# A change to a kernel

A Trainium2 kernel in Tile for eight cores. Each change is traced through the code before it is run; then its result is given, and at the end why.

## The inputs

From the reference program:

~~~python
kernel_name = 'mk_xattn_seq_d2_seqx_r4_e4fad8'
~~~

The reference program's inputs, by name, type and shape, before any split over the cores:

~~~text
x: bfloat16 [4, 512, 320]
ctx_2048: bfloat16 [4, 512, 512]
fside_S_0: bfloat16 [512]
L0_xattn_Wq: bfloat16 [320, 320]
L0_xattn_Wk: bfloat16 [320, 512]
L0_xattn_Wv: bfloat16 [320, 512]
L0_xattn_Wk_ip: bfloat16 [320, 512]
L0_xattn_Wv_ip: bfloat16 [320, 512]
L0_xattn_Wo: bfloat16 [320, 320]
L0_xattn_bo: bfloat16 [320]
L1_xattn_W_q: bfloat16 [320, 320]
L1_xattn_W_k: bfloat16 [512, 320]
L1_xattn_W_v: bfloat16 [512, 320]
L1_xattn_W_k_ip: bfloat16 [512, 320]
L1_xattn_W_v_ip: bfloat16 [512, 320]
L1_xattn_W_out: bfloat16 [320, 320]
L1_xattn_b_out: bfloat16 [320]
~~~

## The kernel

This version passes the check below.

~~~python
from concourse import mybir
import concourse.bass as bass
from concourse.libnrt import PhysicalAddress, logical_to_physical_core_id
from concourse.kernels.custom_comms.operand import get_peer_info
BF = mybir.dt.bfloat16
F32 = mybir.dt.float32
AF = mybir.ActivationFunctionType
ALU = mybir.AluOpType
AX = mybir.AxisListType
H, D, C, CC, S, L = 20, 16, 320, 512, 256, 512
TXT = 77
Z_LO, Z_HI = 1e-6, 1e14
G0 = (0, 128, 192)
def input_shard_spec():
    return {
        "x": (("core_a", "core_b"), "hbm", None),
        "ctx_2048": (("core_a", "core_b"), None, None),
        "fside_S_0": ("hbm",),
    }
class K:
    def __init__(self, tc, ins, outs):
        self.tc, self.nc, self.ins, self.outs = tc, tc.nc, ins, outs
        self._ev = 0
        self.fillers = []
    def ev(self, out, in_):
        self._ev += 1
        if self._ev % 2:
            self.nc.vector.tensor_copy(out, in_)
        else:
            self.nc.scalar.copy(out, in_)
    def rsqrt(self, a):
        self.nc.scalar.activation(a, a, AF.Ln)
        self.nc.scalar.activation(a, a, AF.Exp, scale=-0.5)
    def mmt(self, shape, dt=F32):
        return self.ps_mm.tile(shape, dt, name="mm", tag="mm")
    def t(self, shape, name, dt=BF):
        return self.cp.tile(shape, dt, name=name)
    def fill(self, n=1):
        for _ in range(n):
            if self.fillers:
                self.fillers.pop(0)()
    def load(self):
        nc, ins, t = self.nc, self.ins, self.t
        self.x = t([128, 2, 320], "x")
        self.ET = t([128, 4, 512], "ET")
        self.WkT, self.WkiT, self.WvT, self.WviT = (t([128, 4, 320], n) for n in ("WkT", "WkiT", "WvT", "WviT"))
        def rows(eng, name, w):
            a = t([64, 5, w], name)
            eng.dma_start(out=a[:], in_=ins[name].rearrange("(c p) e -> p c e", p=64))
            return a
        def crows(eng, name):
            a = t([128, 3, 320], name)
            src = ins[name]
            nc.gpsimd.memset(a[0:64, 2, :], 0.0)
            eng.dma_start(out=a[:, 0:2, :], in_=src[0:256, :].rearrange("(c p) e -> p c e", p=128))
            eng.dma_start(out=a[64:128, 2, :], in_=src[256:320, :])
            return a
        def erows(eng, name, w):
            a = t([128, 4, w], name)
            eng.dma_start(out=a[:, :, 0:320], in_=ins[name].rearrange("(c p) e -> p c e", p=128))
            return a
        sy, sc = nc.sync, nc.scalar
        sc.dma_start(out=self.x[:], in_=ins["x"][0].rearrange("(c p) e -> p c e", p=128))
        self.Wq = rows(sc, "L0_xattn_Wq", 320)
        sy.dma_start_transpose(out=self.ET[:], in_=ins["ctx_2048"][0])
        sy.dma_start_transpose(out=self.WkiT[:], in_=ins["L0_xattn_Wk_ip"][:, :])
        sy.dma_start_transpose(out=self.WkT[:], in_=ins["L0_xattn_Wk"][:, :])
        sy.dma_start_transpose(out=self.WviT[:], in_=ins["L0_xattn_Wv_ip"][:, :])
        sy.dma_start_transpose(out=self.WvT[:], in_=ins["L0_xattn_Wv"][:, :])
        self.WoT = t([128, 3, 320], "WoT")
        sy.dma_start_transpose(out=self.WoT[:, 0:2], in_=ins["L0_xattn_Wo"][:, 0:256])
        sy.dma_start_transpose(out=self.WoT[:, 2:3], in_=ins["L0_xattn_Wo"][:, 192:320])
        self.Wk1 = erows(sy, "L1_xattn_W_k", 320)
        self.Wq1 = crows(sy, "L1_xattn_W_q")
        self.Wv1 = erows(sy, "L1_xattn_W_v", 324)
        self.Wki1 = erows(sy, "L1_xattn_W_k_ip", 320)
        self.Wvi1 = erows(sy, "L1_xattn_W_v_ip", 320)
        self.Wo1 = crows(sy, "L1_xattn_W_out")
        self.bo = t([128, 3], "bo")
        self.brow = t([128, 320], "brow")
        nc.gpsimd.memset(self.brow[:], 0.0)
        self.fs = t([128, 2], "fs")
        sy.dma_start(out=self.bo[:, 0:2], in_=ins["L0_xattn_bo"][0:256].rearrange("(c p) -> p c", p=128))
        sy.dma_start(out=self.bo[:, 2:3], in_=ins["L0_xattn_bo"][192:320].rearrange("(c p) -> p c", p=128))
        sy.dma_start(out=self.brow[0:1, :], in_=ins["L0_xattn_bo"][:].unsqueeze(0))
        sy.dma_start(out=self.brow[1:2, :], in_=ins["L1_xattn_b_out"][:].unsqueeze(0))
        sy.dma_start(out=self.fs[:], in_=ins["fside_S_0"][:].rearrange("(c p) -> p c", p=128))
    def warm(self, n):
        junk = self.ps_pv.tile([128, 512], F32, name="pv", tag="pv")
        for _ in range(n):
            self.nc.tensor.matmul(junk[:], self.ones[:, 0:128], self.ones[:], start=True, stop=True)
    def consts(self):
        nc, cp = self.nc, self.cp
        g = nc.gpsimd
        self.id = cp.tile([128, 128], BF, name="ident")
        self.ones = ones = cp.tile([128, 512], BF, name="ones")
        nc.vector.memset(ones[:], 1.0)
        g.affine_select(out=self.id[:], in_=ones[:, 0:128], pattern=[[-1, 128]], compare_op=ALU.is_equal,
                        fill=0.0, base=0, channel_multiplier=1)
        self.warm(9)
        bd = cp.tile([128, 3, 20], BF, name="bd")
        bd0 = cp.tile([128, 3, 20], BF, name="bd0")
        for k in range(3):
            g.affine_select(out=bd0[:, k], in_=ones[:, 0:20], pattern=[[-16, 20]], compare_op=ALU.is_ge,
                            fill=0.0, base=G0[k], channel_multiplier=1)
            g.affine_select(out=bd[:, k], in_=bd0[:, k], pattern=[[16, 20]], compare_op=ALU.is_ge,
                            fill=0.0, base=15 - G0[k], channel_multiplier=-1)
        g.memset(bd[0:64, 2], 0.0)
        self.bd = bd
        self.par = cp.tile([128, 2], F32, name="par")
        bv = bd[:, 0, 0:8].rearrange("p (a b) -> p b a", b=2)
        nc.vector.reduce_sum(self.par[:], bv, axis=AX.X)
        self.mt = cp.tile([128, 2], F32, name="mt")
        onef = cp.tile([128, 1], F32, name="onef")
        nc.vector.memset(onef[:], 1.0)
        g.affine_select(out=self.mt[:, 0:1], in_=onef[:], pattern=[[0, 1]], compare_op=ALU.is_ge,
                        fill=0.0, base=TXT - 1, channel_multiplier=-1)
        g.affine_select(out=self.mt[:, 1:2], in_=onef[:], pattern=[[0, 1]], compare_op=ALU.is_ge,
                        fill=0.0, base=-TXT, channel_multiplier=1)
        self.m508 = cp.tile([128, 1], F32, name="m508")
        g.affine_select(out=self.m508[:], in_=onef[:], pattern=[[0, 1]], compare_op=ALU.is_ge,
                        fill=0.0, base=123, channel_multiplier=-1)
        t = self.t
        self.ETz = t([128, 4, 512], "ETz")
        self.ETi = t([128, 4, 4], "ETi")
        self.xT = t([128, 2, 3, 128], "xT")
        self.WqT = t([128, 3, 320], "WqT")
        self.kT0 = t([128, 2, 3, 256], "kT0")
        self.own = t([128, 2248], "own")
        self.full = t([128, 2, 2248], "full")
        self.kT1 = self.full[:, :, 0:768].rearrange("p h (g k) -> p h g k", g=3)
        self.kT1o = self.own[:, 0:768].rearrange("p (g k) -> p g k", g=3)
        self.U = self.full[:, :, 768:1408].rearrange("p h (b k) -> p h b k", b=5)
        self.Uo = self.own[:, 768:1408].rearrange("p (b k) -> p b k", b=5)
        self.V1 = self.full[:, :, 1408:2248].rearrange("p h (c a d) -> p h c a d", c=2, a=20)
        self.V1o = self.own[:, 1408:2248].rearrange("p (c a d) -> p c a d", c=2, a=20)
        self.ETzo = t([128, 4, 256], "ETzo")
        self.ETk = t([128, 4, 128], "ETk")
        self.m1 = t([128, 4], "m1", F32)
        self.kT0s = t([128, 2, 3, 256], "kT0s")
        self.kT1s = t([128, 2, 3, 256], "kT1s")
        self.qbd0 = t([128, 2, 2, 3, 128], "qbd0")
        self.qbd1 = t([128, 2, 2, 3, 128], "qbd1")
        self.qbd0s = t([128, 2, 2, 3, 128], "qbd0s")
        self.qbd1s = t([128, 2, 2, 3, 128], "qbd1s")
        self.qT1 = t([128, 2, 3, 128], "qT1")
        self.V00 = t([128, 20, 34], "V00")
        self.V0 = t([128, 3, 20, 17], "V0")
        self.attn0 = t([128, 2, 320], "attn0")
        self.attn1 = t([128, 2, 320], "attn1")
        self.aT0 = t([128, 2, 3, 128], "aT0")
        self.aT1 = t([128, 2, 3, 128], "aT1")
        self.x1T = t([128, 2, 3, 128], "x1T")
        self.prob = t([128, 2, 128], "prob")
        g.memset(self.prob[:], 0.0)
        self.pT = t([128, 2, 128], "pT")
        self.o = [t([128, 320], f"o{k}") for k in range(2)]
        self.every = [t([128, 8, 320], f"every{k}") for k in range(2)]
        self.counts = t([128, 8, 24], "counts")
        self.okb = t([128, 24], "okb")
        g.memset(self.okb[:], 0.0)
        self.okt = t([128, 100], "okt", F32)
        self.flag = t([1, 1], "flag", mybir.dt.int32)
        self.rz0 = t([128, 2, 20, 2], "rz0", F32)
        self.raw = t([128, 2, 20, 22], "raw", F32)
        self.ipS = t([128, 2, 80], "ipS", F32)
        self.ripn = t([128, 4], "ripn", F32)
        self.En = t([128, 4, 4], "En")
        self.kib = t([128, 3, 20, 4], "kib")
        self.vib = t([128, 3, 20, 4], "vib")
        self.VW = t([128, 320], "VW")
        g.memset(self.VW[:], 0.0)
        nc.vector.memset(self.WqT[0:64, 2], 0.0)
        g.memset(self.V0[:, :, :, 16], 1.0)
        for k in range(2):
            g.tensor_copy(self.V00[:, :, 17 * k + 16], self.mt[:, k:k + 1].to_broadcast([128, 20]))
        g.memset(self.m1[:, 0:3], 1.0)
        g.tensor_copy(self.m1[:, 3:4], self.m508[:])
    def wqT(self):
        nc = self.nc
        p = [self.mmt([128, 2, 320], BF), self.mmt([128, 320], BF)]
        for c in range(3):
            for r in range(5):
                o = (p[1] if c == 2 else p[0][:, c])[:, r * 64:(r + 1) * 64]
                nc.tensor.transpose(o, self.Wq[:, r, G0[c]:G0[c] + 128], self.id[0:64, 0:64])
        nc.vector.tensor_copy(self.WqT[:, 0:2], p[0][:])
        nc.scalar.copy(self.WqT[64:128, 2], p[1][64:128])
    def rowsT(self, src, o, eng):
        nc = self.nc
        p = self.mmt([128, 3, 128], BF)
        for g in range(3):
            nc.tensor.transpose(p[:, g, :], src[:, G0[g]:G0[g] + 128], self.id[:])
        eng(o, p[:])
    def q_proj(self, W, xT, qbd, qs, qT=None):
        nc = self.nc
        p = self.mmt([128, 3, 128])
        for g in range(3):
            for kc in range(3):
                nc.tensor.matmul(p[:, g], W[:, kc, G0[g]:G0[g] + 128], xT[:, kc], start=kc == 0, stop=kc == 2)
        pf = p[:].rearrange("p g s -> p (g s)")
        nc.vector.tensor_tensor(qbd.rearrange("p h g s -> p h (g s)"), pf.unsqueeze(1).to_broadcast([128, 2, 384]),
                                self.par[:].unsqueeze(2).to_broadcast([128, 2, 384]), op=ALU.mult)
        self.swap(qs, qbd)
        if qT is not None:
            nc.scalar.copy(qT, p[:])
    def k0(self, g):
        nc = self.nc
        p = self.mmt([128, 512])
        def part(W, lo, hi):
            for ec in range(4):
                nc.tensor.matmul(p[:, lo:hi], W[:, ec, G0[g]:G0[g] + 128], self.ET[:, ec, lo:hi], start=ec == 0, stop=ec == 3)
        part(self.WkiT, TXT, 512)
        def text():
            part(self.WkT, 0, TXT)
            nc.vector.tensor_copy(self.kT0[:, :, g], p[:].rearrange("p (h k) -> p h k", h=2))
            self.swap(self.kT0s[:, :, g], self.kT0[:, :, g])
        return text
    def k1(self):
        nc = self.nc
        for g in range(3):
            p = self.mmt([128, 256])
            for ec in range(4):
                nc.tensor.matmul(p[:], self.Wk1[:, ec, G0[g]:G0[g] + 128], self.ETzo[:, ec, :], start=ec == 0, stop=ec == 3)
            nc.vector.tensor_copy(self.kT1o[:, g], p[:])
    def v0(self, c, k):
        nc = self.nc
        p = self.mmt([128, 320])
        W = self.WviT if k else self.WvT
        for ec in range(4):
            nc.tensor.matmul(p[:], self.ET[:, ec, c * 128:(c + 1) * 128], W[:, ec, :], start=ec == 0, stop=ec == 3)
        pv = p[:].rearrange("p (h d) -> p h d", d=16)
        if c == 0:
            nc.vector.tensor_scalar(self.V00[:, :, 17 * k:17 * k + 16], pv, self.mt[:, k:k + 1], None, op0=ALU.mult)
        else:
            nc.vector.tensor_copy(self.V0[:, c - 1, :, 0:16], pv)
    def ip_tokens(self):
        nc, cp = self.nc, self.cp
        sq, sql, sqf = self.t([128, 4, 4], "sq"), self.t([128, 4, 4], "sql"), self.t([128, 4, 4], "sqf", F32)
        nc.vector.tensor_mul(sqf[:], self.ETi[:], self.ETi[:])
        nc.vector.tensor_copy(sq[:], sqf[:])
        nc.vector.tensor_sub(sql[:], sqf[:], sq[:])
        pn = self.mmt([128, 4])
        for k in range(8):
            nc.tensor.matmul(pn[:], self.ones[:, 0:128], (sq if k < 4 else sql)[:, k % 4, :], start=k == 0, stop=k == 7)
        nc.vector.tensor_scalar(self.ripn[:], pn[:], 1e-24, None, op0=ALU.max)
        self.rsqrt(self.ripn[:])
        nc.vector.tensor_scalar(self.ripn[:], self.ripn[:], 0.5, None, op0=ALU.mult)
    def gram(self):
        nc, o = self.nc, self.ETzo
        p = self.mmt([128, 4, 128])
        for ec in range(4):
            nc.tensor.matmul(p[:, 0:2].rearrange("p b k -> p (b k)"), o[:, ec, 0:128], o[:, ec, :], start=ec == 0, stop=ec == 3)
        for ec in range(4):
            nc.tensor.matmul(p[:, 2], o[:, ec, 128:256], o[:, ec, 128:256], start=ec == 0, stop=ec == 3)
        q = self.mmt([128, 2, 128])
        for ec in range(4):
            nc.tensor.matmul(q[:].rearrange("p b k -> p (b k)"), self.ETk[:, ec, :], self.ETz[:, ec, 256:512], start=ec == 0, stop=ec == 3)
        nc.vector.tensor_copy(self.Uo[:, 0:3:2], p[:, 0:3:2])
        nc.vector.tensor_scalar(self.Uo[:, 1], p[:, 1], 2.0, None, op0=ALU.mult)
        nc.vector.tensor_scalar(self.Uo[:, 3:5], q[:], 2.0, None, op0=ALU.mult)
    def ublk(self, k, m):
        if m < 2:
            return self.U[:, 0, k + m]
        if k >= 2:
            return self.U[:, 1, k + m - 4]
        return self.U[:, k, m + 1]
    def v1(self, c):
        nc = self.nc
        p = self.mmt([128, 324])
        for ec in range(4):
            nc.tensor.matmul(p[:], self.ETzo[:, ec, c * 128:(c + 1) * 128], self.Wv1[:, ec, :], start=ec == 0, stop=ec == 3)
        nc.vector.tensor_copy(self.V1o[:, c, :, 0:16], p[:, 0:320].rearrange("p (h d) -> p h d", d=16))
        nc.vector.tensor_tensor(self.En[:, c], p[:, 320:324], self.ripn[:], op=ALU.mult)
        nc.gpsimd.tensor_copy(self.V1o[:, c, :, 17:21], self.En[:, c].unsqueeze(1).to_broadcast([128, 20, 4]))
    def pair(self):
        tc = self.tc
        with tc.collective(replica_groups=[list(range(8))], shared_outs=[self.full[:]], sems=1, alternate_barrier_sems=True) as cc:
            recv = cc.sems[0]
            for arm in tc.SwitchCoreId([mybir.EngineType.Pool], n=128):
                r = arm.logical % 8
                core = lambda k: PhysicalAddress.from_phys(logical_to_physical_core_id(arm.logical - r + k))
                inc = 0
                for k in (r ^ 1, r):
                    to = get_peer_info(arm.pa, core(k))
                    cc.remote_dma(self.full[:, r % 2, :], self.own[:], remote_sem=recv, pid=to.peer_pid,
                                  routing_id=to.peer_routing_id, dma_engine_mask=to.peer_dma_mask)
                    inc += bin(get_peer_info(core(k), arm.pa).peer_dma_mask).count("1")
                cc.wait_inc(recv, inc, acquire=[self.full[:]])
        self.swap(self.kT1s[:], self.kT1)
    def ib(self, W, o):
        nc = self.nc
        p = self.mmt([128, 3, 4])
        for g in range(3):
            for ec in range(4):
                nc.tensor.matmul(p[:, g], W[:, ec, G0[g]:G0[g] + 128], self.ETi[:, ec, :], start=ec == 0, stop=ec == 3)
        nc.vector.tensor_tensor(o[:], p[:].unsqueeze(2).to_broadcast([128, 3, 20, 4]),
                                self.bd[:].unsqueeze(3).to_broadcast([128, 3, 20, 4]), op=ALU.mult)
    def vw(self):
        nc = self.nc
        p = self.mmt([128, 320])
        for g in range(3):
            nc.tensor.matmul(p[0:80], self.vib[:, g].rearrange("p h n -> p (h n)"), self.Wo1[:, g, :], start=g == 0, stop=g == 2)
        nc.vector.tensor_copy(self.VW[0:80], p[0:80])
    def swap(self, o, a):
        self.nc.sync.dma_start(out=o[0:64], in_=a[64:128])
        self.nc.sync.dma_start(out=o[64:128], in_=a[0:64])
    def scores(self, st, n, kT, qbd, sw=None, guard=None):
        nc = self.nc
        P = self.wp.tile([128, 2, 2, 2, 256], BF, name="P", tag="P", bufs=9)
        mk = lambda: self.ps_sc.tile([128, 2, 2, 256], F32, name="sc", tag="sc")
        def mm(sc, c2, c, i):
            pr = 2 * n + i
            g, j = (pr // 4, pr % 4) if pr < 8 else (2, pr - 6)
            k, q = kT, qbd
            if sw is not None and c2:
                (k, q), j = sw, (j + 2) % 4
            k0 = (c2 * 2 + c) * 128
            nc.tensor.matmul(sc[:, i, c], k[32 * j:32 * j + 32, c2, g, c * 128:c * 128 + 128],
                             q[32 * j:32 * j + 32, st, :, g, :], start=True, stop=guard is None, tile_position=(32 * j, 0))
            if guard is not None:
                nc.tensor.matmul(sc[:, i, c], guard[0][:, k0:k0 + 128], guard[1][:, 2 * pr:2 * pr + 2, :], start=False, stop=True)
        if sw is None:
            for c2 in range(2):
                sc = mk()
                for c in range(2):
                    for i in range(2):
                        mm(sc, c2, c, i)
                nc.scalar.activation(P[:, c2], sc[:], AF.Exp, scale=0.25)
        else:
            sc = [mk(), mk()]
            for c in range(2):
                for c2 in range(2):
                    for i in range(2):
                        mm(sc[c2], c2, c, i)
            for c2 in range(2):
                nc.scalar.activation(P[:, c2], sc[c2][:], AF.Exp, scale=0.25)
        return P
    def pv0(self, st, n, P):
        nc = self.nc
        pv = self.ps_pv.tile([128, 4, 34], F32, name="pv", tag="pv")
        first = True
        for i in range(4):
            h = 4 * n + i
            for c in range(4):
                rhs = self.V00[:, h, :] if c == 0 else self.V0[:, c - 1, h, :]
                o = pv[:, i, :] if c == 0 else pv[:, i, 17:34]
                nc.tensor.matmul(o, P[:, c // 2, i // 2, c % 2, (i % 2) * 128:(i % 2) * 128 + 128], rhs, start=first, stop=(c == 3), skip_group_check=True)
                first = False
        r0 = self.wp.tile([128, 4, 34], F32, name="r0", tag="r0")
        nc.vector.tensor_copy(r0[:], pv[:])
        pvv = r0[:].rearrange("p i (t d) -> p i t d", t=2)
        rz = self.rz0[:, st, 4 * n:4 * n + 4, :]
        nc.vector.reciprocal(rz, pvv[:, :, :, 16])
        tm = self.wp.tile([128, 4, 2, 16], F32, name="tm", tag="tm")
        nc.gpsimd.tensor_tensor(tm[:], pvv[:, :, :, 0:16], rz.unsqueeze(3).to_broadcast([128, 4, 2, 16]), op=ALU.mult)
        av = self.attn0[:, st].rearrange("p (h d) -> p h d", d=16)[:, 4 * n:4 * n + 4, :]
        nc.gpsimd.tensor_add(av, tm[:, :, 0, :], tm[:, :, 1, :])
    def mid_t(self, st):
        self.rowsT(self.attn0[:, st], self.aT0[:, st], self.nc.scalar.copy)
    def mid_a(self, st):
        nc = self.nc
        p = self.mmt([128, 3, 128])
        for g in range(3):
            for kc in range(3):
                nc.tensor.matmul(p[:, g], self.WoT[:, kc, G0[g]:G0[g] + 128], self.aT0[:, st, kc, :], start=kc == 0, stop=kc == 2)
        for g in range(3):
            nc.vector.scalar_tensor_tensor(self.x1T[:, st, g], p[:, g], self.bo[:, g:g + 1], self.xT[:, st, g], op0=ALU.add, op1=ALU.add)
    def mid_b(self, st):
        self.q_proj(self.Wq1, self.x1T[:, st], self.qbd1[:, st], self.qbd1s[:, st], self.qT1[:, st])
    def mid_c(self, st):
        nc = self.nc
        p = self.mmt([128, 3, 32])
        for g in range(3):
            nh = (8, 8, 4)[g]
            nc.tensor.matmul(p[:, g, 0:nh * 4], self.qT1[:, st, g, :],
                             self.kib[:, g, 8 * g:8 * g + nh, :].rearrange("p h n -> p (h n)"), start=True, stop=True)
        nc.vector.tensor_scalar(self.ipS[:, st], p[:].rearrange("p g n -> p (g n)")[:, 0:80], 0.25, None, op0=ALU.mult)
    def ym(self, m, P, z):
        nc = self.nc
        y = self.mmt([128, 512])
        for k in range(m + 1):
            nc.tensor.matmul(y[:], self.ublk(k, m), P[:, k // 2, :, k % 2, :], start=k == 0, stop=k == m)
        nc.vector.tensor_tensor(z[:, m].rearrange("p (i s) -> p i s", i=2), y[:].rearrange("p (i s) -> p i s", i=2), P[:, m // 2, :, m % 2, :], op=ALU.mult)
    def pv1(self, n, P):
        nc = self.nc
        pv = self.ps_pv.tile([128, 4, 22], F32, name="pv", tag="pv")
        first = True
        for i in range(4):
            for c in range(4):
                nc.tensor.matmul(pv[:, i, 0:21], P[:, c // 2, i // 2, c % 2, (i % 2) * 128:(i % 2) * 128 + 128], self.V1[:, c // 2, c % 2, 4 * n + i, :],
                                 start=first, stop=(c == 3), skip_group_check=True)
                first = False
        return pv
    def zadd(self, z, zp, a, b, k):
        self.nc.gpsimd.tensor_add(zp[:, k], z[:, a], z[:, b])
    def zsum(self, st, n, z, pv):
        nc = self.nc
        nz = z.shape[1]
        for i in range(4):
            for c in range(nz):
                nc.tensor.matmul(pv[:, i, 21:22], z[:, c, i * 128:(i + 1) * 128], self.ones[:, 0:1],
                                 start=False, stop=(c == nz - 1), skip_group_check=True)
        if nz < 4:
            nc.vector.tensor_copy(self.raw[:, st, 4 * n:4 * n + 4, :], pv[:])
    def chain(self, st, h0, h1, last=None):
        nc, wp = self.nc, self.wp
        nh = h1 - h0
        r = self.raw[:, st, h0:h1, :]
        t = lambda shape, name: wp.tile(shape, F32, name=name, tag=name + str(nh))
        rz, zf, n2, f = t([128, nh], "rz1"), t([128, nh], "zf"), t([128, nh], "n2"), t([128, nh, 4], "f")
        mx, sm = t([128, nh], "mx"), t([128, nh], "sm")
        bc = lambda a, n: a.unsqueeze(2).to_broadcast([128, nh, n])
        def s0():
            nc.vector.reciprocal(rz[:], r[:, :, 16])
            nc.vector.scalar_tensor_tensor(zf[:], r[:, :, 16], 1e-24, r[:, :, 16], op0=ALU.mult, op1=ALU.mult)
            at = self.attn1[:, st].rearrange("p (h d) -> p h d", d=16)[:, h0:h1, :]
            nc.vector.tensor_tensor(at, r[:, :, 0:16], bc(rz[:], 16), op=ALU.mult)
        def s1():
            nr = nh if last is None else nh - 4
            nc.vector.tensor_tensor(n2[:, 0:nr], r[:, 0:nr, 21], zf[:, 0:nr], op=ALU.max)
            if last is None:
                self.rsqrt(n2[:])
        def s1b():
            nc.vector.tensor_tensor(n2[:, nh - 4:nh], last, zf[:, nh - 4:nh], op=ALU.max)
            self.rsqrt(n2[:])
        def s2():
            nc.vector.tensor_tensor(f[:], r[:, :, 17:21], bc(n2[:], 4), op=ALU.mult)
            ips = self.ipS[:, st].rearrange("p (h n) -> p h n", n=4)[:, h0:h1, :]
            nc.vector.tensor_tensor(f[:], f[:], ips, op=ALU.add)
            nc.vector.reduce_max(mx[:], f[:], axis=AX.X)
            nc.vector.tensor_tensor(f[:], f[:], bc(mx[:], 4), op=ALU.subtract)
            nc.scalar.activation(f[:], f[:], AF.Exp)
        def s3():
            nc.vector.reduce_sum(sm[:], f[:], axis=AX.X)
            nc.vector.reciprocal(sm[:], sm[:])
            pr = self.prob[:, st, 0:80].rearrange("p (h n) -> p h n", n=4)[:, h0:h1, :]
            nc.vector.scalar_tensor_tensor(pr, f[:], self.fs[:, st:st + 1], bc(sm[:], 4), op0=ALU.mult, op1=ALU.mult)
        return [s0, s1, s2, s3] if last is None else [s0, s1, s1b, s2, s3]
    def final_t(self, st):
        nc = self.nc
        self.rowsT(self.attn1[:, st], self.aT1[:, st], nc.scalar.copy)
    def final_p(self, st):
        nc = self.nc
        p = self.mmt([128, 128], BF)
        nc.tensor.transpose(p[:], self.prob[:, st, :], self.id[:])
        nc.scalar.copy(self.pT[:, st], p[:])
    def final_o(self, st):
        nc = self.nc
        self.po = [self.mmt([128, 160]) for _ in range(2)]
        for k, p in enumerate(self.po):
            cs = slice(160 * k, 160 * k + 160)
            nc.tensor.matmul(p[:], self.id[:], self.x[:, st, cs], start=True, stop=False)
            nc.tensor.matmul(p[:], self.ones[:, 0:128], self.brow[:, cs], start=False, stop=False)
            for aT, W in ((self.aT0, self.WoT), (self.aT1, self.Wo1)):
                for kc in range(3):
                    nc.tensor.matmul(p[:], aT[:, st, kc, :], W[:, kc, cs], start=False, stop=False)
    def final(self, st):
        nc = self.nc
        for k, p in enumerate(self.po):
            cs = slice(160 * k, 160 * k + 160)
            nc.tensor.matmul(p[:], self.pT[:, st], self.VW[:, cs], start=False, stop=True)
            (nc.scalar.copy if k else nc.vector.tensor_copy)(self.o[st][:, cs], p[:])
    def store(self, st, every):
        nc = self.nc
        ov = self.outs[0].rearrange("b (h s p) c -> p (b h) s c", h=2, s=2)
        for k in range(4):
            eng = (nc.sync, nc.scalar)[k % 2] if st else nc.sync
            eng.dma_start(out=ov[:, 2 * k:2 * k + 2, st], in_=every[:, 2 * k:2 * k + 2, 0:320])
    def gather(self, st):
        tc = self.tc
        every = self.every[st]
        outs = [every[:]] + ([self.counts[:]] if st else [])
        with tc.collective(replica_groups=[list(range(8))], shared_outs=outs, sems=1 + st, alternate_barrier_sems=True) as cc:
            recv = cc.sems[0]
            if st:
                inc = cc.remote_dma_broadcast_einops(self.counts[:], self.okb[:], remote_sem=cc.sems[1], repeat="R p f -> S p R f")
                cc.wait_inc(cc.sems[1], inc, acquire=[self.counts[:]])
            for arm in tc.SwitchCoreId([mybir.EngineType.Pool], n=128):
                r = arm.logical % 8
                core = lambda k: PhysicalAddress.from_phys(logical_to_physical_core_id(arm.logical - r + k))
                to = get_peer_info(arm.pa, core(0))
                cc.remote_dma(every[:, r, :], self.o[st][:], remote_sem=recv, pid=to.peer_pid, routing_id=to.peer_routing_id, dma_engine_mask=to.peer_dma_mask)
                if r == 0:
                    inc = sum(bin(get_peer_info(core(k), core(0)).peer_dma_mask).count("1") for k in range(8))
                    cc.wait_inc(recv, inc, acquire=[every[:]])
        self.store(st, every)
    def exchange(self, st):
        tc = self.tc
        every = self.every[st]
        with tc.collective(replica_groups=[list(range(8))], shared_outs=[every[:]], sems=1) as cc:
            (recv,) = cc.sems
            inc = cc.remote_dma_broadcast_einops(every[:], self.o[st][:], remote_sem=recv, repeat="R p f -> S p R f")
            cc.wait_inc(recv, inc, acquire=[every[:]])
        self.store(st, every)
    def check(self, z, ok, n, a, b):
        g = self.nc.gpsimd
        lo = self.wp.tile([128, n], F32, name="lo", tag=f"lo{n}")
        hi = self.wp.tile([128, n], F32, name="hi", tag=f"hi{n}")
        g.tensor_scalar(lo[:], z, a, None, op0=ALU.is_ge)
        g.tensor_scalar(hi[:], z, b, None, op0=ALU.is_le)
        g.tensor_tensor(ok, lo[:], hi[:], op=ALU.mult)
    def check0(self, st):
        self.check(self.rz0[:, st].rearrange("p h t -> p (h t)"), self.okt[:, 40 * st:40 * st + 40], 40, 1.0 / Z_HI, 1.0 / Z_LO)
    def check1(self, st):
        self.check(self.raw[:, st, :, 16], self.okb[:, 4:24] if st else self.okt[:, 80:100], 20, Z_LO, Z_HI)
    def check_sum(self):
        s = self.t([128, 1], "oksum", F32)
        self.nc.vector.reduce_sum(s[:], self.okt[:], axis=AX.X)
        self.nc.vector.tensor_copy(self.okb[:, 0:1], s[:])
    def verdict(self):
        nc = self.nc
        s = self.t([128, 1], "okall", F32)
        sb = self.t([128, 2], "okallb")
        nc.vector.reduce_sum(s[:], self.counts[:].rearrange("p r k -> p (r k)"), axis=AX.X)
        nc.vector.tensor_scalar(s[:], s[:], 960.0, None, op0=ALU.is_equal)
        nc.vector.tensor_copy(sb[:], s[:].to_broadcast([128, 2]))
        p = self.mmt([1, 2])
        nc.tensor.matmul(p[:], self.ones[:, 0:1], sb[:], start=True, stop=True)
        nc.vector.tensor_scalar(self.flag[:], p[:, 0:1], 127.5, None, op0=ALU.is_lt)
    def guard_rows(self, st, kT, qbd, split, kill):
        nc, cp = self.nc, self.cp
        mx = self.wp.tile([128, 20, 2], F32, name="gmx", tag="gmx", bufs=1)
        for h in range(20):
            pr, hh = h // 2, h % 2
            g, j = (pr // 4, pr % 4) if pr < 8 else (2, pr - 6)
            p = self.mmt([128, 512])
            nc.tensor.matmul(p[:], qbd[32 * j:32 * j + 32, st, hh, g, :], kT[32 * j:32 * j + 32, :, g, :],
                             start=True, stop=True, tile_position=(32 * j, 0))
            nc.vector.reduce_max(mx[:, h, 0:1], p[:, 0:split], axis=AX.X)
            nc.vector.reduce_max(mx[:, h, 1:2], p[:, split:512], axis=AX.X)
        m4 = self.wp.tile([128, 20, 4], BF, name="gm4", tag="gm4", bufs=1)
        nc.vector.tensor_scalar(m4[:, :, 0:2], mx[:], -1.0, None, op0=ALU.mult)
        nc.vector.scalar_tensor_tensor(m4[:, :, 2:4], mx[:], -1.0, m4[:, :, 0:2], op0=ALU.mult, op1=ALU.subtract)
        if kill:
            nc.vector.memset(m4[:, :, 1], -1e30)
            nc.vector.memset(m4[:, :, 3], 0.0)
        rows = self.wp.tile([128, 20, 128], BF, name="grow", tag="grow", bufs=1)
        nc.vector.memset(rows[:], 0.0)
        for h0 in range(0, 20, 4):
            p = self.mmt([4, 4, 128], BF)
            for i in range(4):
                nc.tensor.transpose(p[:, i], m4[:, h0 + i, :], self.id[:])
            nc.vector.tensor_copy(rows[0:4, h0:h0 + 4], p[:])
        mk = self.wp.tile([128, 4, 4], BF, name="gmk", tag="gmk", bufs=1)
        nc.vector.memset(mk[:], 0.0)
        for k in (0, 2):
            if kill:
                nc.vector.memset(mk[:, 0:3, k], 1.0)
                nc.vector.tensor_copy(mk[:, 3, k:k + 1], self.m508[:])
                nc.vector.tensor_scalar(mk[:, 3, k + 1:k + 2], self.m508[:], -1.0, 1.0, op0=ALU.mult, op1=ALU.add)
            else:
                nc.vector.memset(mk[:, 1:4, k + 1], 1.0)
                nc.vector.tensor_copy(mk[:, 0, k:k + 2], self.mt[:])
        ind = self.wp.tile([128, 512], BF, name="gind", tag="gind", bufs=1)
        nc.vector.memset(ind[:], 0.0)
        p = self.mmt([4, 4, 128], BF)
        for c in range(4):
            nc.tensor.transpose(p[:, c], mk[:, c, :], self.id[:])
        nc.vector.tensor_copy(ind[0:4], p[:].rearrange("r c k -> r (c k)"))
        return ind, rows
    def guarded(self, st):
        gr = self.guard_rows(st, self.kT0, self.qbd0, TXT, False)
        for n in range(5):
            self.pv0(st, n, self.scores(st, n, self.kT0, self.qbd0, guard=gr))
        self.mid_t(st)
        self.mid_a(st)
        self.mid_b(st)
        self.mid_c(st)
        gr = self.guard_rows(st, self.kT1, self.qbd1, 508, True)
        for n in range(5):
            P = self.scores(st, n, self.kT1, self.qbd1, guard=gr)
            z = self.wp.tile([128, 4, 512], BF, name="z", tag="z")
            for m in range(4):
                self.ym(m, P, z)
            pv = self.pv1(n, P)
            self.zsum(st, n, z, pv)
            self.nc.scalar.copy(self.raw[:, st, 4 * n:4 * n + 4, :], pv[:])
        for f in self.chain(st, 0, 20):
            f()
        self.final_t(st)
        self.final_p(st)
        self.final_o(st)
        self.final(st)
        self.exchange(st)
    def fallback(self):
        tc, nc = self.tc, self.nc
        fl = nc.values_load(self.flag[0:1, 0:1], min_val=0, max_val=1)
        with tc.If(fl != 0, preferred_fallthrough_block=False):
            self.guarded(0)
            self.guarded(1)
    def startup(self):
        nc = self.nc
        V = nc.vector.tensor_copy
        self.rowsT(self.x[:, 0], self.xT[:, 0], V)
        self.rowsT(self.x[:, 1], self.xT[:, 1], nc.scalar.copy)
        self.warm(4)
        self.wqT()
        self.warm(4)
        self.q_proj(self.WqT, self.xT[:, 0], self.qbd0[:, 0], self.qbd0s[:, 0])
        self.warm(4)
        self.k0(0)()
        self.t1 = self.k0(1)
        g = nc.gpsimd
        g.tensor_copy(self.ETi[:], self.ET[:, :, 508:512])
        g.memset(self.ETz[:, :, 508:512], 0.0)
        g.tensor_copy(self.ETz[:, :, 0:508], self.ET[:, :, 0:508])
        half = nc.gpsimd.partition_id() % 2
        g.tensor_copy(self.ETzo[:], self.ETz[:, :, bass.ds(half * 256, 256)])
        g.tensor_copy(self.ETk[:], self.ETz[:, :, bass.ds(half * 128, 128)])
        m1o = self.t([128, 2], "m1o", F32)
        g.tensor_copy(m1o[:], self.m1[:, bass.ds(half * 2, 2)])
        g.tensor_copy(self.V1o[:, :, :, 16], m1o[:].unsqueeze(2).to_broadcast([128, 2, 20]))
        g.tensor_copy(self.Wv1[:, :, 320:324], self.ETi[:])
        g.memset(self.WoT[0:64, 2], 0.0)
        for e in self.every:
            g.memset(e[:], 0.0)
    def main(self):
        V = self.nc.vector.tensor_copy
        L0 = [(st, n) for st in range(2) for n in range(5)]
        P, R = {}, {}
        sw0, sw1 = (self.kT0s, self.qbd0s), (self.kT1s, self.qbd1s)
        sc0 = lambda u: P.__setitem__(u, self.scores(*L0[u], self.kT0, self.qbd0, sw0 if u > 4 else None))
        sc1 = lambda u: R.__setitem__(u, self.scores(*L0[u], self.kT1, self.qbd1, sw1 if u % 5 else None))
        pv0 = lambda u: self.pv0(*L0[u], P.pop(u))
        k0, v0 = self.k0, self.v0
        sc0(0)
        self.t1()
        self.q_proj(self.WqT, self.xT[:, 1], self.qbd0[:, 1], self.qbd0s[:, 1])
        sc0(1)
        v0(1, 1), v0(2, 1), k0(2)()
        sc0(2)
        v0(3, 1), v0(0, 1), v0(0, 0)
        sc0(3)
        pv0(0), self.k1(), pv0(1)
        sc0(4)
        self.ip_tokens(), self.gram(), pv0(2)
        sc0(5)
        pv0(3), self.v1(0), self.v1(1), pv0(4)
        self.pair()
        sc0(6)
        pv0(5), self.mid_t(0)
        sc0(7)
        self.mid_a(0), pv0(6)
        sc0(8)
        self.mid_b(0), pv0(7)
        sc0(9)
        pv0(8)
        sc1(0)
        sc1(1)
        ib = self.ib
        late = {
            0: [lambda: sc1(2), lambda: pv0(9), lambda: ib(self.Wki1, self.kib), None],
            1: [lambda: sc1(3), lambda: self.mid_t(1), lambda: ib(self.Wvi1, self.vib), lambda: self.mid_a(1)],
            2: [lambda: sc1(4), lambda: self.mid_b(1), self.vw, lambda: self.mid_c(0)],
            3: [lambda: sc1(5), None, None, None],
            4: [lambda: (sc1(6), self.check0(0), self.check0(1)), lambda: self.mid_c(1), None, None],
        }
        prev = None
        cs = {}
        def zs():
            v, z, pv = prev
            self.zsum(*L0[v], z, pv)
        def st(v, k):
            if v in cs and k < len(cs[v]):
                cs[v][k]()
        for v in range(10):
            Pv = R.pop(v)
            j = late.get(v, [(lambda: sc1(v + 2)) if v < 8 else None, None, None, None])
            j = [f or (lambda: None) for f in j]
            z = self.wp.tile([128, 4, 512], BF, name="z", tag="z")
            zp = self.wp.tile([128, 2, 512], BF, name="zp", tag="zp") if v < 9 else None
            if v == 5:
                cs[5] = self.chain(0, 0, 20)
            if v == 7:
                cs[7] = self.chain(1, 0, 8)
            self.ym(3, Pv, z)
            j[0]()
            self.ym(0, Pv, z)
            if zp is not None:
                self.zadd(z, zp, 3, 0, 0)
            if prev is not None:
                zs()
            if v == 9:
                pv = self.pv1(4, Pv)
                self.nc.scalar.copy(self.raw[:, 1, 16:20, 0:21], pv[:, :, 0:21])
                self.check1(1)
                c = self.chain(1, 8, 20, pv[:, :, 21])
                c[0]()
                c[1]()
            self.ym(2, Pv, z)
            j[1]()
            st(v, 0)
            st(v, 1)
            self.ym(1, Pv, z)
            if zp is not None:
                self.zadd(z, zp, 2, 1, 1)
                z = zp
            if v < 9:
                pv = self.pv1(L0[v][1], Pv)
            j[2]()
            j[3]()
            st(v, 2)
            st(v, 3)
            if v == 6:
                self.final_t(0)
                self.check1(0)
                self.check_sum()
            if v == 7:
                self.final_p(0)
                self.final_o(0)
                self.final(0)
                self.gather(0)
            prev = (v, z, pv)
        self.final_t(1)
        zs()
        c[2]()
        self.final_o(1)
        c[3]()
        c[4]()
        self.final_p(1)
        self.final(1)
        self.gather(1)
        self.verdict()
    def run(self):
        tc = self.tc
        with tc.tile_pool(name="cp", bufs=1) as self.cp, tc.tile_pool(name="wp", bufs=4) as self.wp, \
             tc.tile_pool(name="psc", bufs=2, space=bass.MemoryType.PSUM) as self.ps_sc, \
             tc.tile_pool(name="ppv", bufs=1, space=bass.MemoryType.PSUM) as self.ps_pv, \
             tc.tile_pool(name="pmm", bufs=3, space=bass.MemoryType.PSUM) as self.ps_mm:
            self.nc.scalar.preload_act_table_set("natural_log_exp_and_others")
            with tc.manual_schedule(engines={mybir.EngineType.Pool, mybir.EngineType.PE}):
                self.consts()
                self.load()
                self.startup()
                self.main()
            self.fallback()
def kernel(tc, ins, outs):
    K(tc, ins, outs).run()
~~~

## The check

Each version is built for the chip and then run in the instruction-level simulator with its race detector on. The run must end, and the outputs must be finite and agree with the reference within bounds. A version can fail by a data race, a semaphore race, a deadlock, NaN or inf, wrong values, a read of memory that it has not written, or a refusal by the build. The simulator fills memory that was never written with NaN and refuses most reads of bytes that still belong to an earlier tile. Tile gives a tile its slot at its first write; tiles of one tag take their slots in the order in which the code first writes them, while other ready work may be reordered; a deadlock over slots is found when the kernel is built. The race detector takes semaphore waits and drains, with what follows from them, as order. Queue order serves between TensorE's matmuls and transposes, except in the row-tile case below; on another engine it does not order a compute instruction's write after an earlier compute instruction's read, whatever the distance. It also counts as data races, when nothing orders them, two engines on one PSUM bank and 32-partition quadrant, reads included; two matmuls from different row tiles of one tiling mode into one bank and quadrant; and two Pool instructions in which different Q7 cores both read or both write the same 16 partitions, the cores being counted from each operand's start partition. A wait on an engine's compute instruction covers its earlier compute instructions. Most reads of SBUF or PSUM bytes last written under another tensor's name are refused, padding included.

## Change 1, to the kernel above

~~~diff
--- before.py
+++ after.py
@@ -137,11 +137,9 @@
         self.ETzo = t([128, 4, 256], "ETzo")
         self.ETk = t([128, 4, 128], "ETk")
         self.m1 = t([128, 4], "m1", F32)
-        self.kT0s = t([128, 2, 3, 256], "kT0s")
         self.kT1s = t([128, 2, 3, 256], "kT1s")
         self.qbd0 = t([128, 2, 2, 3, 128], "qbd0")
         self.qbd1 = t([128, 2, 2, 3, 128], "qbd1")
-        self.qbd0s = t([128, 2, 2, 3, 128], "qbd0s")
         self.qbd1s = t([128, 2, 2, 3, 128], "qbd1s")
         self.qT1 = t([128, 2, 3, 128], "qT1")
         self.V00 = t([128, 20, 34], "V00")
@@ -165,7 +163,6 @@
         self.raw = t([128, 2, 20, 22], "raw", F32)
         self.ipS = t([128, 2, 80], "ipS", F32)
         self.ripn = t([128, 4], "ripn", F32)
-        self.En = t([128, 4, 4], "En")
         self.kib = t([128, 3, 20, 4], "kib")
         self.vib = t([128, 3, 20, 4], "vib")
         self.VW = t([128, 320], "VW")
@@ -191,7 +188,7 @@
         for g in range(3):
             nc.tensor.transpose(p[:, g, :], src[:, G0[g]:G0[g] + 128], self.id[:])
         eng(o, p[:])
-    def q_proj(self, W, xT, qbd, qs, qT=None):
+    def q_proj(self, W, xT, qbd, qs=None, qT=None):
         nc = self.nc
         p = self.mmt([128, 3, 128])
         for g in range(3):
@@ -200,8 +197,8 @@
         pf = p[:].rearrange("p g s -> p (g s)")
         nc.vector.tensor_tensor(qbd.rearrange("p h g s -> p h (g s)"), pf.unsqueeze(1).to_broadcast([128, 2, 384]),
                                 self.par[:].unsqueeze(2).to_broadcast([128, 2, 384]), op=ALU.mult)
-        self.swap(qs, qbd)
         if qT is not None:
+            self.swap(qs, qbd)
             nc.scalar.copy(qT, p[:])
     def k0(self, g):
         nc = self.nc
@@ -213,15 +210,13 @@
         def text():
             part(self.WkT, 0, TXT)
             nc.vector.tensor_copy(self.kT0[:, :, g], p[:].rearrange("p (h k) -> p h k", h=2))
-            self.swap(self.kT0s[:, :, g], self.kT0[:, :, g])
         return text
-    def k1(self):
-        nc = self.nc
-        for g in range(3):
-            p = self.mmt([128, 256])
-            for ec in range(4):
-                nc.tensor.matmul(p[:], self.Wk1[:, ec, G0[g]:G0[g] + 128], self.ETzo[:, ec, :], start=ec == 0, stop=ec == 3)
-            nc.vector.tensor_copy(self.kT1o[:, g], p[:])
+    def k1(self, g):
+        nc = self.nc
+        p = self.mmt([128, 256])
+        for ec in range(4):
+            nc.tensor.matmul(p[:], self.Wk1[:, ec, G0[g]:G0[g] + 128], self.ETzo[:, ec, :], start=ec == 0, stop=ec == 3)
+        nc.vector.tensor_copy(self.kT1o[:, g], p[:])
     def v0(self, c, k):
         nc = self.nc
         p = self.mmt([128, 320])
@@ -247,16 +242,18 @@
         nc.vector.tensor_scalar(self.ripn[:], self.ripn[:], 0.5, None, op0=ALU.mult)
     def gram(self):
         nc, o = self.nc, self.ETzo
-        p = self.mmt([128, 4, 128])
+        p = self.mmt([128, 3, 128])
         for ec in range(4):
             nc.tensor.matmul(p[:, 0:2].rearrange("p b k -> p (b k)"), o[:, ec, 0:128], o[:, ec, :], start=ec == 0, stop=ec == 3)
         for ec in range(4):
             nc.tensor.matmul(p[:, 2], o[:, ec, 128:256], o[:, ec, 128:256], start=ec == 0, stop=ec == 3)
+        nc.vector.tensor_copy(self.Uo[:, 0:3:2], p[:, 0:3:2])
+        nc.vector.tensor_scalar(self.Uo[:, 1], p[:, 1], 2.0, None, op0=ALU.mult)
+    def gram2(self):
+        nc = self.nc
         q = self.mmt([128, 2, 128])
         for ec in range(4):
             nc.tensor.matmul(q[:].rearrange("p b k -> p (b k)"), self.ETk[:, ec, :], self.ETz[:, ec, 256:512], start=ec == 0, stop=ec == 3)
-        nc.vector.tensor_copy(self.Uo[:, 0:3:2], p[:, 0:3:2])
-        nc.vector.tensor_scalar(self.Uo[:, 1], p[:, 1], 2.0, None, op0=ALU.mult)
         nc.vector.tensor_scalar(self.Uo[:, 3:5], q[:], 2.0, None, op0=ALU.mult)
     def ublk(self, k, m):
         if m < 2:
@@ -270,23 +267,19 @@
         for ec in range(4):
             nc.tensor.matmul(p[:], self.ETzo[:, ec, c * 128:(c + 1) * 128], self.Wv1[:, ec, :], start=ec == 0, stop=ec == 3)
         nc.vector.tensor_copy(self.V1o[:, c, :, 0:16], p[:, 0:320].rearrange("p (h d) -> p h d", d=16))
-        nc.vector.tensor_tensor(self.En[:, c], p[:, 320:324], self.ripn[:], op=ALU.mult)
-        nc.gpsimd.tensor_copy(self.V1o[:, c, :, 17:21], self.En[:, c].unsqueeze(1).to_broadcast([128, 20, 4]))
-    def pair(self):
-        tc = self.tc
-        with tc.collective(replica_groups=[list(range(8))], shared_outs=[self.full[:]], sems=1, alternate_barrier_sems=True) as cc:
-            recv = cc.sems[0]
-            for arm in tc.SwitchCoreId([mybir.EngineType.Pool], n=128):
-                r = arm.logical % 8
-                core = lambda k: PhysicalAddress.from_phys(logical_to_physical_core_id(arm.logical - r + k))
-                inc = 0
-                for k in (r ^ 1, r):
-                    to = get_peer_info(arm.pa, core(k))
-                    cc.remote_dma(self.full[:, r % 2, :], self.own[:], remote_sem=recv, pid=to.peer_pid,
-                                  routing_id=to.peer_routing_id, dma_engine_mask=to.peer_dma_mask)
-                    inc += bin(get_peer_info(core(k), arm.pa).peer_dma_mask).count("1")
-                cc.wait_inc(recv, inc, acquire=[self.full[:]])
-        self.swap(self.kT1s[:], self.kT1)
+        nc.vector.tensor_tensor(self.V1o[:, c, :, 17:21], p[:, 320:324].unsqueeze(1).to_broadcast([128, 20, 4]),
+                                self.ripn[:].unsqueeze(1).to_broadcast([128, 20, 4]), op=ALU.mult)
+    def pair(self, cc, k, a, b):
+        for arm in self.tc.SwitchCoreId([mybir.EngineType.Pool], n=128):
+            r = arm.logical % 8
+            core = lambda k: PhysicalAddress.from_phys(logical_to_physical_core_id(arm.logical - r + k))
+            inc = 0
+            for c in (r ^ 1, r):
+                to = get_peer_info(arm.pa, core(c))
+                cc.remote_dma(self.full[:, r % 2, a:b], self.own[:, a:b], remote_sem=cc.sems[k], pid=to.peer_pid,
+                              routing_id=to.peer_routing_id, dma_engine_mask=to.peer_dma_mask)
+                inc += bin(get_peer_info(core(c), arm.pa).peer_dma_mask).count("1")
+            cc.wait_inc(cc.sems[k], inc, acquire=[self.full[:, :, a:b]])
     def ib(self, W, o):
         nc = self.nc
         p = self.mmt([128, 3, 4])
@@ -304,36 +297,40 @@
     def swap(self, o, a):
         self.nc.sync.dma_start(out=o[0:64], in_=a[64:128])
         self.nc.sync.dma_start(out=o[64:128], in_=a[0:64])
-    def scores(self, st, n, kT, qbd, sw=None, guard=None):
-        nc = self.nc
-        P = self.wp.tile([128, 2, 2, 2, 256], BF, name="P", tag="P", bufs=9)
-        mk = lambda: self.ps_sc.tile([128, 2, 2, 256], F32, name="sc", tag="sc")
-        def mm(sc, c2, c, i):
-            pr = 2 * n + i
-            g, j = (pr // 4, pr % 4) if pr < 8 else (2, pr - 6)
-            k, q = kT, qbd
-            if sw is not None and c2:
-                (k, q), j = sw, (j + 2) % 4
-            k0 = (c2 * 2 + c) * 128
-            nc.tensor.matmul(sc[:, i, c], k[32 * j:32 * j + 32, c2, g, c * 128:c * 128 + 128],
-                             q[32 * j:32 * j + 32, st, :, g, :], start=True, stop=guard is None, tile_position=(32 * j, 0))
-            if guard is not None:
-                nc.tensor.matmul(sc[:, i, c], guard[0][:, k0:k0 + 128], guard[1][:, 2 * pr:2 * pr + 2, :], start=False, stop=True)
-        if sw is None:
-            for c2 in range(2):
-                sc = mk()
-                for c in range(2):
-                    for i in range(2):
-                        mm(sc, c2, c, i)
-                nc.scalar.activation(P[:, c2], sc[:], AF.Exp, scale=0.25)
-        else:
-            sc = [mk(), mk()]
-            for c in range(2):
-                for c2 in range(2):
-                    for i in range(2):
-                        mm(sc[c2], c2, c, i)
-            for c2 in range(2):
-                nc.scalar.activation(P[:, c2], sc[c2][:], AF.Exp, scale=0.25)
+    def sc_mm(self, sc, st, n, kT, qbd, c2, c, i, off=0, guard=None):
+        nc = self.nc
+        pr = 2 * n + i
+        g, j = (pr // 4, pr % 4) if pr < 8 else (2, pr - 6)
+        j = (j + off) % 4
+        k0 = (c2 * 2 + c) * 128
+        nc.tensor.matmul(sc[:, i, c], kT[32 * j:32 * j + 32, c2, g, c * 128:c * 128 + 128],
+                         qbd[32 * j:32 * j + 32, st, :, g, :], start=True, stop=guard is None, tile_position=(32 * j, 0))
+        if guard is not None:
+            nc.tensor.matmul(sc[:, i, c], guard[0][:, k0:k0 + 128], guard[1][:, 2 * pr:2 * pr + 2, :], start=False, stop=True)
+    def ptile(self):
+        return self.wp.tile([128, 2, 2, 2, 256], BF, name="P", tag="P", bufs=9)
+    def sct(self):
+        return self.ps_sc.tile([128, 2, 2, 256], F32, name="sc", tag="sc")
+    def half(self, P, c2, st, n, kT, qbd, guard=None):
+        sc = self.sct()
+        for c in range(2):
+            for i in range(2):
+                self.sc_mm(sc, st, n, kT, qbd, c2, c, i, 0, guard)
+        self.nc.scalar.activation(P[:, c2], sc[:], AF.Exp, scale=0.25)
+    def scores(self, st, n, kT, qbd, guard=None):
+        P = self.ptile()
+        for c2 in range(2):
+            self.half(P, c2, st, n, kT, qbd, guard)
+        return P
+    def scores4(self, st, n, kT, qbd, kTs, qbds):
+        P = self.ptile()
+        sc = [self.sct(), self.sct()]
+        for c in range(2):
+            for i in range(2):
+                self.sc_mm(sc[0], st, n, kT, qbd, 0, c, i)
+                self.sc_mm(sc[1], st, n, kTs, qbds, 1, c, i, 2)
+        for c2 in range(2):
+            self.nc.scalar.activation(P[:, c2], sc[c2][:], AF.Exp, scale=0.25)
         return P
     def pv0(self, st, n, P):
         nc = self.nc
@@ -596,8 +593,9 @@
         self.warm(4)
         self.wqT()
         self.warm(4)
-        self.q_proj(self.WqT, self.xT[:, 0], self.qbd0[:, 0], self.qbd0s[:, 0])
-        self.warm(4)
+        self.q_proj(self.WqT, self.xT[:, 0], self.qbd0[:, 0])
+        self.ip_tokens()
+        self.warm(3)
         self.k0(0)()
         self.t1 = self.k0(1)
         g = nc.gpsimd
@@ -615,45 +613,55 @@
         for e in self.every:
             g.memset(e[:], 0.0)
     def main(self):
-        V = self.nc.vector.tensor_copy
         L0 = [(st, n) for st in range(2) for n in range(5)]
         P, R = {}, {}
-        sw0, sw1 = (self.kT0s, self.qbd0s), (self.kT1s, self.qbd1s)
-        sc0 = lambda u: P.__setitem__(u, self.scores(*L0[u], self.kT0, self.qbd0, sw0 if u > 4 else None))
-        sc1 = lambda u: R.__setitem__(u, self.scores(*L0[u], self.kT1, self.qbd1, sw1 if u % 5 else None))
+        def H(u, c2):
+            if not c2:
+                P[u] = self.ptile()
+            self.half(P[u], c2, *L0[u], self.kT0, self.qbd0)
+        def sc1(u):
+            if u in (0, 1, 5):
+                R[u] = self.scores(*L0[u], self.kT1, self.qbd1)
+            else:
+                R[u] = self.scores4(*L0[u], self.kT1, self.qbd1, self.kT1s, self.qbd1s)
         pv0 = lambda u: self.pv0(*L0[u], P.pop(u))
-        k0, v0 = self.k0, self.v0
-        sc0(0)
-        self.t1()
-        self.q_proj(self.WqT, self.xT[:, 1], self.qbd0[:, 1], self.qbd0s[:, 1])
-        sc0(1)
-        v0(1, 1), v0(2, 1), k0(2)()
-        sc0(2)
-        v0(3, 1), v0(0, 1), v0(0, 0)
-        sc0(3)
-        pv0(0), self.k1(), pv0(1)
-        sc0(4)
-        self.ip_tokens(), self.gram(), pv0(2)
-        sc0(5)
-        pv0(3), self.v1(0), self.v1(1), pv0(4)
-        self.pair()
-        sc0(6)
-        pv0(5), self.mid_t(0)
-        sc0(7)
-        self.mid_a(0), pv0(6)
-        sc0(8)
-        self.mid_b(0), pv0(7)
-        sc0(9)
-        pv0(8)
+        k0, v0, k1, v1 = self.k0, self.v0, self.k1, self.v1
+        H(0, 0), H(0, 1), self.t1(), self.gram()
+        H(1, 0), self.gram2()
+        H(1, 1), v0(1, 1)
+        H(2, 0), v0(2, 1)
+        H(2, 1)
+        t2 = k0(2)
+        H(3, 0), t2(), self.q_proj(self.WqT, self.xT[:, 1], self.qbd0[:, 1])
+        H(3, 1), v0(3, 1)
+        H(4, 0), v0(0, 1)
+        H(4, 1), v0(0, 0)
+        with self.tc.collective(replica_groups=[list(range(8))], shared_outs=[self.full[:]], sems=2, alternate_barrier_sems=True) as cc:
+            pv0(0)
+            H(5, 0), k1(0), pv0(1)
+            H(5, 1), k1(1), pv0(2)
+            H(6, 0), k1(2), pv0(3)
+            H(6, 1), pv0(4)
+            self.pair(cc, 0, 0, 768)
+            v1(0)
+            H(7, 0), self.mid_t(0)
+            v1(1)
+            H(7, 1)
+            self.pair(cc, 1, 768, 2248)
+        self.swap(self.kT1s[:], self.kT1)
+        self.mid_a(0)
+        pv0(5), H(8, 0), pv0(6)
+        self.mid_b(0)
+        H(8, 1), pv0(7)
         sc1(0)
-        sc1(1)
+        H(9, 0), pv0(8), H(9, 1)
         ib = self.ib
         late = {
-            0: [lambda: sc1(2), lambda: pv0(9), lambda: ib(self.Wki1, self.kib), None],
-            1: [lambda: sc1(3), lambda: self.mid_t(1), lambda: ib(self.Wvi1, self.vib), lambda: self.mid_a(1)],
-            2: [lambda: sc1(4), lambda: self.mid_b(1), self.vw, lambda: self.mid_c(0)],
-            3: [lambda: sc1(5), None, None, None],
-            4: [lambda: (sc1(6), self.check0(0), self.check0(1)), lambda: self.mid_c(1), None, None],
+            0: [lambda: sc1(1), None, lambda: ib(self.Wki1, self.kib), None],
+            1: [lambda: sc1(2), lambda: pv0(9), lambda: ib(self.Wvi1, self.vib), None],
+            2: [lambda: sc1(3), lambda: self.mid_t(1), self.vw, lambda: self.mid_a(1)],
+            3: [lambda: sc1(4), lambda: self.mid_b(1), lambda: self.mid_c(0), None],
+            4: [lambda: (sc1(5), self.check0(0), self.check0(1)), lambda: sc1(6), lambda: self.mid_c(1), None],
         }
         prev = None
         cs = {}
~~~

### Trace

1. The diff, hunk by hunk.
 - `kT0s`, `qbd0s` and `En` are dropped from `consts`.
 - `q_proj` swaps only when `qT` is given. `k0` loses its swap.
 - `k1(g)` does one group per call.
 - `gram` is split: `p` becomes `[128, 3, 128]`, and `gram2` holds `q` and `Uo[:, 3:5]`.
 - `v1` writes `V1o[:, c, :, 17:21]` on VectorE straight from PSUM and `ripn`.
 - `pair(cc, k, a, b)` sends a column range on `cc.sems[k]`. The collective is opened in `main` with `sems=2`.
 - `scores` is split into `sc_mm`, `ptile`, `sct`, `half`, `scores`, `scores4` (tags `P`, `sc`).
 - `startup` calls `self.ip_tokens()` after the first `q_proj`; one `warm(4)` becomes `warm(3)`.
 - `main` is reordered, with half-units `H(u, c2)` and a new `late` table.

2. Removed names. Could a reader of `kT0s`, `qbd0s` or `En` remain? The swap in `k0` is gone, the one in `q_proj` runs only when `qT` is given, `sw0` is gone, and `v1` no longer uses `En`. `guarded` uses only `kT0`, `qbd0`, `kT1`, `qbd1`. `mid_b` still passes `qbd1s` and `qT1`, so its swap runs. No dangling name.

3. `gram`. `p[:, 0:2]` and `p[:, 2]` fill three blocks of 512 bytes, 1536 bytes in one bank. `Uo[:, 0:3:2]` reads blocks 0 and 2, `Uo[:, 1]` block 1, and `gram2` writes 3 and 4. All five blocks of `Uo` have a writer, and all are written before `pair(cc, 1, 768, 2248)`.

4. `v1`. `p[:, 320:324]` is the one PSUM tensor input and `ripn` is in SBUF; the Trainium skill's PSUM page allows VectorE one PSUM tensor input. Both broadcasts are `[128, 20, 4]`, and the output is bf16 in SBUF. Legal. `ripn` must be written before this; its writer is `ip_tokens`, now in `startup`.

5. The moved `ip_tokens`. Its first instruction is `nc.vector.tensor_mul(sqf[:], self.ETi[:], self.ETi[:])`. Who writes `ETi` before it? `consts` has only `self.ETi = t([128, 4, 4], "ETi")`, which allocates and writes nothing; there is no memset of it among the memsets of `consts`. `load` writes `ET`, not `ETi`.
 The only write is in `startup`: `g.tensor_copy(self.ETi[:], self.ET[:, :, 508:512])`.

6. Is that copy still after the call? The new order in `startup` is `rowsT`, `rowsT`, `warm(4)`, `wqT`, `warm(4)`, `q_proj`, `ip_tokens`, `warm(3)`, `k0(0)()`, `self.t1 = self.k0(1)`, `g = nc.gpsimd`, then the copy into `ETi`. The hunk adds one net line and ends with `g = nc.gpsimd` as context; the next hunk starts at `for e in self.every`, and its offset (615 to 613) agrees with no change between. So the copy stands after the read in trace order. In the old code `ip_tokens` ran in `main` after `sc0(4)`, well past the copy.

7. Could the scheduler put the copy first? Dependencies are recorded from trace order: at the `tensor_mul` there is no earlier write of `ETi`, so no read-after-write edge exists. The later Pool copy instead becomes a write after that read. The copy therefore waits for the read, and cannot feed it. On every schedule the `tensor_mul` reads 16 elements per partition that nothing has written.

8. What follows from the read. A tile takes its slot at its first write; here the first access is a read. Whether this is stopped when traced or when the simulator touches the bytes, it is a read of never-written memory. If it went on, the NaN would enter `sqf`, then `sq` and `pn`; that would be a later consequence.

9. `pair`. The first call sends `0:768` after `k1(0)`, `k1(1)`, `k1(2)`. The second sends `768:2248` after `gram`, `gram2`, `v1(0)`, `v1(1)`; column 16 of `V1o` is written in `startup`. Each range has its own semaphore, so an increment for one range cannot meet the other's wait, and `acquire` matches the range. `swap(self.kT1s[:], self.kT1)` follows both waits. The generator of the collective's barriers is not printed; nothing in the printed lines conflicts.

10. PSUM slots. `sc` is 4 KiB, two banks, times 2 is 4; `pv` 1; `mm` 3; total 8. `self.t1` holds one `mm` tile across `H(0, 0)` and `H(0, 1)`, which allocate only `sc`. `t2 = k0(2)` holds one across `H(3, 0)`. Neither blocks.

11. `scores4`. Bank `i` of `sc[0]` takes row tile `j` for both `c`; bank `i` of `sc[1]` takes `(j + 2) % 4`. Do two row tiles meet in one bank? `pr = 2n + i` fixes `j` per bank, and `c` only moves within it, so no. The swapped operands `kT1s`, `qbd1s` match offset 2.

12. `P` slots. The tenth `P` tile, `P[8]` counted from 0 at `H(8, 0)`, comes after `pv0(5)`; at `H(9, 0)` units 8 and 9 plus `R[0]` are live once `pv0(7)` has been issued. Under 9. `sc1(1)` in `late[0]` precedes `R.pop(1)`, and `sc1(6)` in `late[4]` precedes the default `sc1(7)` at `v == 5`. No gap.

13. Weighing. The hunks other than `startup` close. The one fault is certain on every schedule and early: `ip_tokens` reads `ETi` before its only writer. The forecast is a refused read of memory never written; NaN further on is second, since it needs the read to be let through.

Verdict before the run: it reads memory that it has not written, or goes out of bounds (chance of passing: 3 in 100).

### Result

The version read memory that it had not written, or went out of bounds.

~~~text
concourse.bass_interp.WorkerFailure: Worker process crashed during simulation: 1 (exit code 1), 2 (exit code 1), 3 (exit code 1), 4 (exit code 1), 5 (exit code 1), 6 (exit code 1), 7 (exit code 1), 8 (exit code 1)
Worker 1 raised RuntimeError: Attempt to read data for sbuf tensor ETi_145 (id: 15) accessed memory that's uninitialized
(The other workers' errors are in this exception's `raised`, and on stderr.)
~~~

## Trying a fix

Steps 5 to 7 found this fault: the message's tensor `ETi_145` is `ETi`, read uninitialized by the `tensor_mul` of the moved `ip_tokens`. The repair must supply its copy from `ET` first; hoisting that copy keeps the early `ip_tokens` and leaves the Pool order unchanged.

~~~diff
--- before.py
+++ after.py
@@ -595,4 +595,5 @@
         self.warm(4)
         self.q_proj(self.WqT, self.xT[:, 0], self.qbd0[:, 0])
+        nc.gpsimd.tensor_copy(self.ETi[:], self.ET[:, :, 508:512])
         self.ip_tokens()
         self.warm(3)
@@ -600,5 +601,4 @@
         self.t1 = self.k0(1)
         g = nc.gpsimd
-        g.tensor_copy(self.ETi[:], self.ET[:, :, 508:512])
         g.memset(self.ETz[:, :, 508:512], 0.0)
         g.tensor_copy(self.ETz[:, :, 0:508], self.ET[:, :, 0:508])
~~~

The copy is now traced before `tensor_mul`, so the read waits for it, and the copy waits for the load of `ET`. No Pool instruction stood between the two places, and `ip_tokens` returns its one `mm` tile before `k0` opens others, so no deadlock over slots is added. The main risk is a fault that the first one hid, most likely in the collective with two semaphores and compute inside it; the printed lines show none. Chance of passing: 80 in 100.

The patched version passed the check.

The run confirms that the hoisted copy cures the fault, and that no second fault hid behind it in the simulator; the patched version was not run on a chip. The patch adds no order beyond the read of `ETi` after its writer, gives up no part of the change, and keeps the early `ip_tokens`. The forecast's risk in the collective did not show.

## Why change 1 failed

Dependencies follow trace order: a read of an SBUF tile such as `ETi` gets a read-after-write edge only from a write traced before it, and a write of the same bytes traced later must wait for that read. In the first passing kernel the copy into `ETi` stood in the same place, but `ip_tokens` was called in `main`, after `sc0(4)`, hence after all of `startup`; that order protected it.

On a chip. The multiply would square whatever bytes lie there, and columns 17:21 of `V1o` would be computed from them (not run).

The trace in hindsight. The forecast was right, by the real cause; steps 5 to 7 decided it. Step 12 miscounts: "The tenth `P` tile, `P[8]`" is the ninth, since `P[0]` to `P[7]` come first; the tenth is `R[0]`. The 9 slots still suffice there. Step 9's "follows both waits" is false as an order: `wait_inc` executes nothing by default, and the swap of `kT1` reads columns 0:768, which only the first `acquire=` names. The result settles step 8's doubt: the refusal came in simulation, not while tracing. Step 9 leaned on barriers that are not printed; the patched version keeps those lines and passed.

To carry over. When a helper is called earlier, list every buffer it reads and check that each one's writer is traced before that read, because Tile's dependencies follow trace order and a later write cannot feed an earlier read.
